# A change to a kernel

A Trainium2 kernel in raw Bass. Each change is traced through the code before it is run; then its result is given, and at the end why.

## The inputs

From the reference program:

~~~python
kernel_name = 'mk_cond_resid_d2_seqx_r4_fb6a28'
~~~

The reference program's inputs, by name, type and shape:

~~~text
x: float32 [4, 512, 256]
cond_1024: float32 [4, 256]
L0_cond_w_q: float32 [256, 256]
L0_cond_b_q: float32 [256]
L0_cond_w_k: float32 [256, 256]
L0_cond_b_k: float32 [256]
L0_cond_w_v: float32 [256, 256]
L0_cond_b_v: float32 [256]
L0_cond_w_o: float32 [256, 256]
L0_cond_b_o: float32 [256]
L0_cond_w_f1: float32 [256, 1024]
L0_cond_b_f1: float32 [1024]
L0_cond_w_f2: float32 [1024, 256]
L0_cond_b_f2: float32 [256]
L0_cond_w_ada: float32 [256, 1536]
L0_cond_b_ada: float32 [1536]
L1_cond_Wx: float32 [256, 1024]
L1_cond_Wh: float32 [256, 1024]
L1_cond_b: float32 [1024]
~~~

## The kernel

This version passes the check below. Parts that the changes do not touch are left out, as marked.

~~~python
import math
from contextlib import ExitStack
import numpy as np
import concourse.bass as bass
from concourse import mybir
F32 = mybir.dt.float32
F16 = mybir.dt.float16
I32 = mybir.dt.int32
ALU = mybir.AluOpType
ACT = mybir.ActivationFunctionType
AX = mybir.AxisListType
B, T, D, H, FF, P = 4, 512, 256, 16, 1024, 128
HD = D // H
KD = D // P
KF = FF // P
NB = T // P
NT = B * NB
HP = H // 2
GC = 4 * D // P
EPS, LN_EPS = 1e-7, 1e-6
MAX_TANH = float(np.float32(1.0 - 1e-5))
REACH = float(np.arctanh(np.float64(MAX_TANH)))
def _beta(a, b):
    return math.exp(math.lgamma(a) + math.lgamma(b) - math.lgamma(a + b))
HEAD = _beta(HD / 2, 0.5) / _beta(D / 2, 0.5)
TINY = 1e-30
QK_UP = 256.0
V_UP = 4096.0
H_UP = 2.0 ** 14
SERIES_BELOW = 0.01
class Chain:
    def __init__(self, eng, sem, held, per_round):
        self.eng, self.sem, self.held, self.per_round, self.base, self.n = eng, sem, held, per_round, 0, 0
    def round(self, number):
        self.base, self.n = (number - 1) * self.per_round, 0
    def link(self, ins):
        self.n += 1
        ins.then_inc(self.sem, 1)
        self.eng.wait_ge(self.sem, self.base + self.n)
        self.eng.sem_inc(self.held, 1)
    def full(self):
        assert self.n == self.per_round, (self.n, self.per_round)
NUMBERS = 1100
PAIR_SLOTS = 2 * HP
LEAD = 4
ATT = B * PAIR_SLOTS + LEAD
HEADS, HEADS_SUM, HEADS_ROOT, WHOLE, PROJECT = 0, 1, 2, 3, 4
SQUARES = PROJECT + 3
TANH, SCALE, SUM, LOG, NORM = SQUARES + 5, SQUARES + 7, SQUARES + 8, SQUARES + 13, SQUARES + 16
ROUND = 16
HIDDEN, HIDDEN_SLOTS = NORM + 2, 6
SECOND = tuple(HIDDEN + HIDDEN_SLOTS * 2 * (p + 1) for p in range(2))
GATES = (HIDDEN + HIDDEN_SLOTS * B, SECOND[1] + 6)
def bass_hyperbolic_block_then_lstm(nc, x, cond, w_q, b_q, w_k, b_k, w_v, b_v, w_o, b_o, w_f1, b_f1, w_f2, b_f2,
                                    w_ada, b_ada, w_x, w_h, b_l, out):
    ctx = ExitStack()
    with ctx:
        def sb(name, shape, dt=F32):
            return ctx.enter_context(nc.sbuf_tensor(name, shape, dt))
        def sem(name):
            return ctx.enter_context(nc.semaphore(name))
# ... lines 62 to 64 left out
        wx = sb("wx", [P, KD, 4 * D])
        wh16 = sb("wh16", [P, 2, KD, 4 * D], F16)
        bo = sb("bo", [P, D])
        bf1 = sb("bf1", [P, FF])
# ... lines 69 to 72 left out
        ident = sb("ident", [P, P])
        ident16 = sb("ident16", [P, P], F16)
        ones = sb("ones", [P, P])
        adac = sb("adac", [P, 6 * KD, B])
        gates = sb("gates", [P, 2, B, D])
        cst = sb("cst", [P, 3, NT])
        xs = sb("xs", [P, 2, B, D])
        qhl = sb("qhl", [P, NT, H, 2 * HD], F16)
        kT = sb("kT", [P, B, HP, T], F16)
        vs = sb("vs", [P, B, NB, H, 2 * HD + 1], F16)
        xsq = sb("xsq", [P, NT])
        kap = sb("kap", [P, NT + 1])
        kmn = sb("kmn", [P, NT + 1])
        hs = sb("hs", [P, KD, B, P])
        arena = sb("arena", [P, 2, P * GC * B])
        xw = arena[:, :, :].rearrange("p a (t g b) -> p (a t) g b", g=GC, b=B)
        flat = arena[:, :, :].rearrange("p a n -> p (a n)")
        wada = flat[:, 0:KD * 6 * D].rearrange("p (k n) -> p k n", k=KD)
        xin = flat[:, KD * 6 * D:KD * 6 * D + (NT + 1) * D].rearrange("p (t d) -> p t d", d=D)
        weights = sb("weights", [P, 2, 2, NB, 2 * P], F16)
        wh = weights[:, :, :, :, :].rearrange("p a b c d -> p (a b c d)").bitcast(F32).rearrange("p (k n) -> p k n", k=KD)
        place = sb("place", [P, 4 * B * D])
        wqkv = place[:, 0:1536].rearrange("p (k a d) -> p k a d", k=KD, a=3)
        bqkv = place[:, 1536:2304].rearrange("p (a d) -> p a d", a=3)
        lin = place[:, 2304:3072].rearrange("p (a d) -> p a d", a=3)
        qk = place[:, 3072:3584].rearrange("p (a d) -> p a d", a=2)
        o4, a4, ga4, x24 = (place[:, i * B * D:(i + 1) * B * D].rearrange("p (b d) -> p b d", b=B) for i in range(4))
        waste = place[:, 2 * D:4 * D]
        waste2 = place[:, 0:2 * D]
        vlow = place[:, 2 * B * D:2 * B * D + D].rearrange("p (h e) -> p h e", h=H)
        tmp = sb("tmp", [P, FF])
        xn = sb("xn", [P, D])
        uT = sb("uT", [P, 2, KD, P])
        usq = sb("usq", [P, KD, P])
        fT = sb("fT", [P, KF, P])
        v32 = fT[:, 0:D // P, :].rearrange("p c t -> p (c t)").rearrange("p (h e) -> p h e", h=H)
        c0B = fT[:, :, :].rearrange("p c t -> p (c t)").rearrange("p (k b t) -> p k b t", k=KD, b=B)
        words = sb("words", [P, H * 2 * HD])
        stack = words[:].bitcast(F16).rearrange("p (h a e) -> p h a e", h=H, a=2)
        spare = words[:, 0:D]
        qbd = sb("qbd", [P, HP, 2 * P], F16)
        sc = sb("sc", [P, NUMBERS])
        c0 = xn[0:B, :]
        c0T = sb("c0T", [P, KD, B])
        h0c = sb("h0c", [P, GC, B])
        mv6 = sb("mv6", [P, 6])
        mv = sb("mv", [P, NT, 2])
        mv4 = sb("mv4", [P, B, 2])
        ot = place[:, B * D:2 * B * D]
        big1 = sb("big1", [P, 8])
        h16 = sb("h16", [P, KD, B, 2], F16)
        gA = sb("gA", [P, 16])
        gF = sb("gF", [P, 8])
        gO = sb("gO", [P, 8])
        h32 = sb("h32", [P, KD * B])
        tA = sb("tA", [P, 16])
        tO = sb("tO", [P, 8])
        oU = sb("oU", [P, 8])
        cmul = sb("cmul", [P, 8, 3])
        cadd = sb("cadd", [P, 8, 3])
        cnew = sb("cnew", [P, 8, 3])
        tC = sb("tC", [P, 8])
        unit = sb("unit", [P, GC])
        psum = ctx.enter_context(nc.psum_tensor("psum", [P, 8, 512], F32))
        bank = [psum[:, i, :] for i in range(8)]
        pF, pO, pA = bank[5], bank[6], bank[7]
        def x_tile(j, b):
            return xs[:, j % 2, b, :] if isinstance(j, int) else xs[:, bass.ds(j % 2, 1), b, :].rearrange("p o d -> p (o d)")
        def tile_of(t, b):
            if isinstance(b, int):
                return t[:, b]
            part = t[:, bass.ds(b, 1)]
            return part.rearrange("p o a b c -> p (o a) b c") if len(t.shape) == 5 else part.rearrange("p o a b -> p (o a) b")
        def sums(h, n=1):
            w, at_ = 2 * HD + 1, h % (H // 2)
            return bank[2 + 2 * (h // (H // 2))][:, at_ * w:(at_ + n) * w]
        def half_words(i):
            return bank[i].bitcast(F16)
        names = """achain ada_s adap c0t c0t_s consts dinit gp gp_s h0_s h0p held hsc l_A l_F l_O l_c l_cc l_gA
            l_gF l_gO l_h32 l_hi l_hs l_ig l_init l_lo l_oU l_tA l_tC l_tF l_tO l_x l_x0 ld_b ld_c ld_h ld_w
            ld_x0 ld_x1 ld_x2 ld_x3 ld_xs ln1 ln1z lnr o_T o_d o_free o_s p_ct p_f p_fq p_vh p_vl t_S0 t_S1 t_e0 t_e1 t_l0 t_l1 p_h p_h2 p_hk p_kT p_kc p_lin p_ln p_mm p_n p_ns
            p_qk p_r p_s1 p_s2 p_sq p_ss p_su p_uT p_usq p_v p_xT p_xn pchain pk st1 t_AV t_E t_L t_S t_X
            t_XT t_XX t_Xc t_a t_a2 t_ab t_ab2 t_ar t_ar2 t_f t_f1 t_fT t_fc t_fs t_ga t_ga2 t_km t_lh t_m1
            t_m2 t_mo t_n t_n3 t_nm t_ns t_o t_oT t_oc t_op t_q t_qT t_qc t_r t_r4 t_r2 t_rh t_s1 t_s6 t_sf t_so
            t_sq t_sqf t_ss t_st t_th t_th2 t_tot t_uT t_us t_w t_w2 t_x2 t_x3 t_xT t_xa t_xa2 t_xc t_xn
            t_xw t_z vchain wmax""".split()
        s = {n: sem("s_" + n) for n in names}
        def hold(eng, name, value):
            eng.wait_ge(s[name], value)
            eng.sem_inc(s["held"], 1)
        at = {}
        def num(name, w=1):
            if name not in at:
                at[name] = (sum(v[1] for v in at.values()), w)
                assert sum(v[1] for v in at.values()) <= NUMBERS
            o, w = at[name]
            return sc[:, o:o + w]
        HALF_DOWN, HALF_UP, DOWN = 0, 1, 2
        def power(ch, dst, src, which, w):
            ch.link(nc.gpsimd.tensor_tensor(dst, src, cst[:, which, 0:w], ALU.pow))
# ... lines 173 to 211 left out
        def clip(ch, dst, nsq, w, a, b, done=None):
            g = nc.gpsimd
            ch.link(g.tensor_scalar(a, nsq, TINY, None, ALU.max))
            power(ch, b, a, HALF_DOWN, w)
            last = g.tensor_scalar(dst, b, REACH, 1.0, ALU.mult, ALU.min)
            if done is None:
                ch.link(last)
            else:
                last.then_inc(done, 1)
        CHUNK = (0, 1, 6, 7, 2, 3, 4, 5)
        UNIT = (0.5,) * 2 + (1.0,) * 2 + (0.5,) * 4
        GATE_BANKS = ((pA, 0, 4, "l_A"), (pF, 4, 2, "l_F"), (pO, 6, 2, "l_O"))
        def gate_cols(bk, n, r):
            return bk[:, r * n * B * 2:(r + 1) * n * B * 2].rearrange("p (c e) -> p c e", e=2)
        WLOADS = 8
        BLOCK_LINKS = 105
        def carried(j, q):
            return (j - 1) * P + q + 1
        def along_attention(eng, j, step, work):
            for i in range(ATT):
                if step:
                    step(carried(j, i), i, i % ROUND)
                for b in range(B):
                    if 0 <= i - b * PAIR_SLOTS < PAIR_SLOTS + LEAD:
                        work(B * j + b, b, i - b * PAIR_SLOTS)
        class Slots:
            def __init__(self, j, step):
                self.j, self.step, self.i = j, step, ATT
            def until(self, slot):
                end = min(ATT + slot, P)
                assert self.i <= end or end == P
                while self.i < end:
                    if self.step:
                        self.step(carried(self.j, self.i), self.i, self.i % ROUND)
                    self.i += 1
            def rest(self):
                self.until(P)
        w32 = [t.rearrange("p (a b c) -> p a b c", a=2, b=NB // 2)
               for t in (tmp[:], fT[:, :, :].rearrange("p c t -> p (c t)"))]
        def low_weights(engine, buf, half):
            kcs = slice(half * NB // 2, (half + 1) * NB // 2)
            return engine.tensor_tensor(weights[:, buf, 1, kcs, :], w32[buf][:, half], weights[:, buf, 0, kcs, :], ALU.subtract)
        block = ctx.enter_context(nc.Block())
        @block.sync
        def _(sp):
            sp.dma_start(c0, cond).then_inc(s["ld_c"], 16)
            for j in range(NB):
                sp.dma_start(xin[:, B * j:B * (j + 1), :], x[:, j * P:(j + 1) * P, :].rearrange("b p d -> p b d")).then_inc(s[f"ld_x{j}"], 16)
            for i, w in enumerate((w_q, w_k, w_v)):
                sp.dma_start(wqkv[:, :, i, :], w.rearrange("(k p) n -> p k n", p=P)).then_inc(s["ld_w"], 16)
            sp.dma_start(wo[:], w_o.rearrange("(k p) n -> p k n", p=P)).then_inc(s["ld_w"], 16)
            sp.dma_start(wf1[:], w_f1.rearrange("(k p) n -> p k n", p=P)).then_inc(s["ld_w"], 16)
            sp.dma_start(wf2[:], w_f2.rearrange("(k p) n -> p k n", p=P)).then_inc(s["ld_w"], 16)
            sp.dma_start(wx[:], w_x.rearrange("(k p) n -> p k n", p=P)).then_inc(s["ld_w"], 16)
            sp.dma_start(blc[:], b_l.rearrange("(c p) -> p c", p=P), allow_slow_non_contiguous=True).then_inc(s["ld_w"], 16)
            for j in range(2):
                sp.dma_start(xs[:, j, :, :], x[:, j * P:(j + 1) * P, :].rearrange("b p d -> p b d")).then_inc(s["ld_xs"], 16)
            sp.sem_inc(s["o_free"], 1)
            def out_block(j):
                for b in range(B):
                    sp.wait_ge(s["o_s"], B * j + b + 1)
                    sp.dma_start(out[b, bass.ds(j * P, P), :], ot[:, b * D:(b + 1) * D]).then_inc(s["o_d"], 16)
                sp.wait_ge(s["o_d"], 16 * B * (j + 1))
                sp.sem_inc(s["o_free"], 1)
            with sp.Fori(0, NB - 2) as j:
                out_block(j)
                sp.dma_start(xs[:, bass.ds(j % 2, 1), :, :].rearrange("p o b d -> p (o b) d"),
                             x[:, bass.ds((j + 2) * P, P), :].rearrange("b p d -> p b d")).then_inc(s["ld_xs"], 16)
            with sp.Fori(NB - 2, NB) as j:
                out_block(j)
            sp.wait_ge(s["o_d"], 16 * NT)
        @block.gpsimd
        def _(pool):
# ... lines 285 to 307 left out
            with pool.Fori(0, NT) as k:
# ... lines 309 to 311 left out
                hold(pool, "p_f", k + 1)
                vh, vl = (vs[:, bass.ds(k % B, 1), bass.ds(k // B, 1), :, i * (HD + 1):i * (HD + 1) + HD].rearrange("p o r h e -> p (o r h) e")
                          for i in range(2))
                g.tensor_tensor(v32, lin[:, 2, :].rearrange("p (h e) -> p h e", e=HD),
# ... lines 316 to 321 left out
            def mobius(ch, n, b0, b1, nsq_x, th, ar, ab):
                w = b1 - b0
                N = lambda name: num(name + "w", B)[:, b0:b1]
# ... lines 325 to 344 left out
            def gate_rows(ready, which, j, b0, b1, done):
                for b in range(b0, b1):
                    hold(pool, ready, B * j + b + 1)
                    g.tensor_tensor(ga4[:, b], a4[:, b], gates[:, which, b, :], ALU.mult).then_inc(s[done], 1)
            def pool_block(ch, j):
# ... lines 350 to 359 left out
                gate_rows("t_a", 0, j, 0, B, "t_ga")
                ch.link(g.tensor_copy(num("xqw", B), xsq[:, bass.ds(B * j, B)] if not isinstance(j, int) else xsq[:, 0:B]))
                hold(pool, "t_n", B * n)
                hold(pool, "t_xa", B * n)
# ... lines 364 to 369 left out
                def cut_back(b):
                    hold(pool, "t_ns", B * j + b + 1)
                    c1 = slice(b, b + 1)
                    clip(ch, num("suw", B)[:, c1], num("nuw", B)[:, c1], 1, num("ca"), num("cb"), s["t_fs"])
                cut_back(0)
                cut_back(1)
                for p in range(2):
                    b0, b1 = 2 * p, 2 * p + 2
                    pair = slice(b0, b1)
                    hold(pool, "t_sqf", 2 * (B * j + b1))
                    ch.link(g.tensor_tensor(num("nfw", B)[:, pair], num("nf0w", B)[:, pair], num("nf1w", B)[:, pair], ALU.add))
# ... lines 381 to 395 left out
            pool_block(ch, 0)
            with pool.Fori(1, NB) as j:
                pool_block(ch, j)
        @block.tensor
        def _(pe):
            mm, tr = nc.tensor.matmul, nc.tensor.transpose
            pe.wait_ge(s["consts"], 1)
            pe.wait_ge(s["ld_c"], 16 * 3)
# ... lines 404 to 407 left out
            for c in range(6 * KD):
                for kc in range(KD):
                    last = mm(bank[1][:, c * B:(c + 1) * B], wada[:, kc, c * P:(c + 1) * P], c0T[:, kc, :],
                              start=kc == 0, stop=kc == KD - 1)
            last.then_inc(s["adap"], 1)
            pe.wait_ge(s["pk"], 1)
            tr(bank[6][0:1, 0:P], big1[:, 2:3], ident[:]).then_inc(s["wmax"], 1)
            pe.wait_ge(s["pk"], 2)
            mm(bank[6][:, 256:257], ones[0:1, :], big1[0:1, 4:5], start=True, stop=True).then_inc(s["wmax"], 1)
            for which in range(2):
                for b in range(B):
                    for kc in range(KD):
                        at_ = (which * 3 + 2) * D
                        last = mm(bank[2 + 2 * which + b // 2][:, (b % 2) * D:(b % 2 + 1) * D], c0B[:, kc, b, :],
                                  wada[:, kc, at_:at_ + D], start=kc == 0, stop=kc == KD - 1, skip_group_check=True)
            last.then_inc(s["gp"], 1)
            def norm_x(k, first):
# ... lines 425 to 433 left out
                for c in range(KD):
                    last = mm(bank[1][:, 0:1], usq[:, c, :], ones[:, 0:1], start=c == 0, stop=c == KD - 1)
                last.then_inc(s["p_n"], 1)
                if not first:
                    pe.wait_ge(s["p_lin"], k)
                for i in range(3):
                    for kc in range(KD):
                        last = mm(bank[2 + i][:, 0:D], uT[:, 0, kc, :], wqkv[:, kc, i, :], start=kc == 0, stop=kc == KD - 1)
                last.then_inc(s["p_mm"], 1)
            pe.wait_ge(s["gp_s"], 1)
            pe.wait_ge(s["ld_w"], 16 * WLOADS)
            pe.sem_inc(s["p_kT"], 1)
            norm_x(0, True)
            pe.wait_ge(s["ld_h"], 16)
            for gi, c in enumerate(CHUNK):
                for kc in range(KD):
                    last = mm(bank[6][:, 64 + gi * B:64 + (gi + 1) * B], wh[:, kc, c * P:(c + 1) * P], c0T[:, kc, :],
                              start=kc == 0, stop=kc == KD - 1, skip_group_check=True)
            last.then_inc(s["h0p"], 1)
            with pe.Fori(0, NT) as k:
                norm_x(k + 1, False)
                pe.wait_ge(s["p_hk"], k + 1)
                pe.wait_ge(s["p_kc"], k + 1)
                for hp in range(HP):
                    last = tr(half_words(5)[:, hp * P:(hp + 1) * P],
                              stack[:, 2 * hp:2 * hp + 2, :, :].rearrange("p h a e -> p (h a e)"), ident16[:])
                last.then_inc(s["p_kT"], 1)
            def q_transposed(n):
                pe.wait_ge(s["t_q"], n)
                for hp in range(HP):
                    last = tr(half_words(3)[:, hp * P:(hp + 1) * P],
                              stack[:, 2 * hp:2 * hp + 2, :, :].rearrange("p h a e -> p (h a e)"), ident16[:])
                last.then_inc(s["t_qT"], 1)
            def scores(k, b, hp, half):
                if half == 0 and hp in (0, HP // 2):
                    pe.wait_ge(s["t_qc"], 4 * k + (2 if hp == 0 else 4))
                pe.wait_ge(s[f"t_e{half}"], HP * k + hp + 1)
                for i in range(NB // 2):
                    kc = half * (NB // 2) + i
                    last = mm(bank[half][:, i * 2 * P:(i + 1) * 2 * P],
                              tile_of(kT, b)[:, hp, kc * P:(kc + 1) * P],
                              qbd[:, hp, :], start=True, stop=True, skip_group_check=True)
                last.then_inc(s[f"t_S{half}"], 1)
            def weighted(k, b, hp, e):
                if e == 0:
                    for half in range(2):
                        pe.wait_ge(s[f"t_l{half}"], HP * k + hp + 3)
                    if hp % (HP // 2) == 0:
                        pe.wait_ge(s["t_o"], 2 * k + 1 + hp // (HP // 2))
                h = 2 * hp + e
                for kc in range(NB):
                    for wl in range(2):
                        last = mm(sums(h), weights[:, hp % 2, wl, kc, e * P:(e + 1) * P], tile_of(vs, b)[:, kc, h, :],
                                  start=kc == 0 and wl == 0, stop=kc == NB - 1 and wl == 1, skip_group_check=True)
                if e == 1:
                    last.then_inc(s["t_AV"], 1)
            def pe_attention(k, b, q):
                hp = q // 2
                if 2 <= hp < HP + 2:
                    weighted(k, b, hp - 2, q % 2)
                if hp < HP:
                    scores(k, b, hp, q % 2)
                if q == LEAD + 1:
                    pe.wait_ge(s["t_qc"], 4 * (k + 1))
                    q_transposed(k + 2)
            def pe_project(j, t):
                if 1 <= t <= B:
                    b = t - 1
                    pe.wait_ge(s["t_op"], B * j + b + 1)
                    if b >= 2:
                        pe.wait_ge(s["t_oc"], B * j + b - 1)
                    for c in range(KD):
                        last = tr(bank[b % 2][:, c * P:(c + 1) * P], ga4[:, b, c * P:(c + 1) * P], ident[:])
                    last.then_inc(s["t_oT"], 1)
                if 2 <= t <= B + 1:
                    b = t - 2
                    pe.wait_ge(s["t_oc"], B * j + b + 1)
                    if b == 0:
                        pe.wait_ge(s["t_qc"], 4 * (B * j + B + 1))
                    if b >= 2:
                        pe.wait_ge(s["t_a"], B * j + b - 1)
                    for kc in range(KD):
                        last = mm(bank[3 + b % 2][:, 0:D], uT[:, b % 2, kc, :], wo[:, kc, :], start=kc == 0, stop=kc == KD - 1)
                    last.then_inc(s["t_mo"], 1)
            def pe_norm(n):
                pe.wait_ge(s["t_xn"], n)
                for c in range(KD):
                    last = tr(bank[0][:, c * P:(c + 1) * P], xn[:, c * P:(c + 1) * P], ident[:])
                last.then_inc(s["t_xT"], 1)
            def pe_hidden(n, q, more):
                if q == 0:
                    pe.wait_ge(s["t_us"], n)
                    for c in range(KD):
                        last = mm(bank[2][:, 0:1], usq[:, c, :], ones[:, 0:1], start=c == 0, stop=c == KD - 1)
                    last.then_inc(s["t_nm"], 1)
                if q in (2, 4):
                    half = q // 2 - 1
                    pe.wait_ge(s["t_f1"], 2 * n - 1 + half)
                    for c in range(KF // 2):
                        cc = half * (KF // 2) + c
                        last = tr(bank[2 + half][:, c * P:(c + 1) * P], tmp[:, cc * P:(cc + 1) * P], ident[:])
                    last.then_inc(s["t_fT"], 1)
                for part in ((0,), (1, 2), (3,), (), (), ())[q]:
                    half, kc = part // 2, part % 2
                    last = mm(bank[half][:, :], uT[:, 0, kc, :], wf1[:, kc, half * 512:(half + 1) * 512],
                              start=kc == 0, stop=kc == KD - 1)
                    if kc == KD - 1:
# ... lines 541 to 544 left out
                for kc in ((), (), (), (0, 1, 2), (3,), (4, 5, 6, 7))[q]:
                    if kc == KF // 2:
                        pe.wait_ge(s["t_fc"], 2 * n)
                    last = mm(bank[4][:, 0:D], fT[:, kc, :], wf2[:, kc, :], start=kc == 0, stop=kc == KF - 1)
                if q == 3 and more:
                    pe_norm(n + 1)
                if q == 5:
                    last.then_inc(s["t_m2"], 1)
            def pe_gates_T(n, b):
                pe.wait_ge(s["t_X"], n)
                for c in range(KD):
                    last = tr(bank[4][:, c * P:(c + 1) * P], x24[:, b, c * P:(c + 1) * P], ident[:])
                last.then_inc(s["t_XT"], 1)
            def pe_gates(j, b, half):
# ... lines 559 to 563 left out
                for gi in range(GC // 2):
                    c = CHUNK[half * (GC // 2) + gi]
                    for kc in range(KD):
                        last = mm(bank[half + 2 * (b % 2)][:, gi * P:(gi + 1) * P], wx[:, kc, c * P:(c + 1) * P], uT[:, b % 2, kc, :],
                                  start=kc == 0, stop=kc == KD - 1, skip_group_check=True)
                last.then_inc(s["t_xw"], 1)
                if half == 1 and b % 2 == 0:
                    pe_gates_T(n + 1, b + 1)
            def put_gates(bk, g0, n, first):
                part = (xw[:, first:first + ROUND, g0:g0 + n, :] if isinstance(first, int) else xw[:, bass.ds(first, ROUND), g0:g0 + n, :])
                mm(bk[:, 0:ROUND * n * B * 2].rearrange("p (t c e) -> p t c e", t=ROUND, e=2)[:, :, :, 0], ident[:], part.rearrange("p t g b -> p t (g b)"),
                   start=True, stop=True, skip_group_check=True)
            def put_round(m, first):
                for (bk, g0, n, made), read in zip(GATE_BANKS, ("l_gA", "l_gF", "l_gO")):
                    pe.wait_ge(s[read], m)
                    put_gates(bk, g0, n, first)
            def pe_step(m, r, more=True):
                pe.wait_ge(s["l_lo"], m)
                for bk, g0, n, made in GATE_BANKS:
                    for g in range(n):
                        cols = gate_cols(bk, n, r)[:, g * B:(g + 1) * B, :]
                        for kc in range(KD):
                            for half in range(2):
                                last = mm(cols, wh16[:, half, kc, (g0 + g) * P:(g0 + g + 1) * P], h16[:, kc, :, :],
                                          start=False, stop=g == n - 1 and kc == KD - 1 and half == 1, skip_group_check=True)
                    last.then_inc(s[made], 1)
                if r == ROUND - 1 and more:
                    put_round(m, m % (2 * P))
            def pe_out(j):
                pe.wait_ge(s["l_hs"], P * (j + 1))
                for b in range(B):
                    for kc in range(KD):
                        last = tr(bank[b][:, kc * P:(kc + 1) * P], hs[:, kc, b, :], ident[:])
                    last.then_inc(s["o_T"], 1)
                pe.wait_ge(s["o_s"], B * (j + 1))
            pe.wait_ge(s["p_kc"], NT + 1)
            pe.wait_ge(s["p_vl"], NT)
            pe.wait_ge(s["l_init"], 2)
            q_transposed(1)
            def whole(j, step):
                along_attention(pe, j, step, pe_attention)
                at = Slots(j, step)
                for t in range(B + 2):
                    at.until(PROJECT + t)
                    pe_project(j, t)
                at.until(NORM + 1)
                pe_norm(B * j + 1)
                for b in range(B):
                    for q in range(HIDDEN_SLOTS):
                        at.until(HIDDEN + b * HIDDEN_SLOTS + q)
                        pe_hidden(B * j + b + 1, q, b < B - 1)
                for p in range(2):
                    at.until(GATES[p])
                    if p == 0:
                        pe.wait_ge(s["t_r4"], B * (j + 1) + 1)
                    pe_gates_T(B * j + 2 * p + 1, 2 * p)
                    for i in range(4):
                        at.until(GATES[p] + 1 + i)
                        pe_gates(j, 2 * p + i // 2, i % 2)
                pe.wait_ge(s["t_xc"], 2 * B * (j + 1))
                at.rest()
            pe.sem_inc(s["t_AV"], 2)
            whole(0, None)
            pe.wait_ge(s["l_x0"], 1)
            for bk, g0, n, made in GATE_BANKS:
                put_gates(bk, g0, n, 0)
            with pe.Fori(1, NB) as j:
                whole(j, lambda m, i, r: pe_step(m, r))
                pe_out(j - 1)
            for i in range(P):
                pe_step((NB - 1) * P + 1 + i, i % ROUND, i < P - 1)
            pe_out(NB - 1)
        @block.scalar
        def _(act):
            A = nc.scalar.activation
            act.dma_start(wada, w_ada.rearrange("(k p) n -> p k n", p=P)).then_inc(s["ld_c"], 16)
            act.dma_start(badac[:], b_ada.rearrange("(c p) -> p c", p=P), allow_slow_non_contiguous=True).then_inc(s["ld_c"], 16)
            act.dma_start(wh, w_h.rearrange("(k p) n -> p k n", p=P)).then_inc(s["ld_h"], 16)
            for i, bias in enumerate((b_q, b_k, b_v)):
# ... lines 643 to 653 left out
            def norm_x(k, b, first):
                if not first:
                    act.wait_ge(s["p_xT"], k)
                A(xn[:], xin[:, bass.ds(k, 1), :].rearrange("p o d -> p (o d)") if not first else xin[:, 0, :], ACT.Identity,
                  scale=kap[:, bass.ds(k, 1)] if not first else kap[:, 0:1],
                  bias=kmn[:, bass.ds(k, 1)] if not first else kmn[:, 0:1]).then_inc(s["p_xn"], 1)
                act.wait_ge(s["p_xT"], k + 1)
                for c in range(KD):
                    last = A(uT[:, 0, c, :], bank[0][:, c * P:(c + 1) * P], ACT.Identity,
                             scale=adac[:, KD + c, bass.ds(b, 1)] if not first else adac[:, KD + c, 0:1],
                             bias=adac[:, c, bass.ds(b, 1)] if not first else adac[:, c, 0:1])
                last.then_inc(s["p_uT"], 1)
                act.wait_ge(s["p_uT"], k + 1)
                A(usq[:, :, :], uT[:, 0, :, :], ACT.Square).then_inc(s["p_usq"], 1)
            act.wait_ge(s["ln1"], 1)
            act.wait_ge(s["ada_s"], 1)
            act.sem_inc(s["p_kc"], 1)
            norm_x(0, 0, True)
            with act.Fori(0, NT) as k:
                act.wait_ge(s["p_lin"], k + 1)
                A(tmp[:, 0:3 * D], lin[:, :, :].rearrange("p a d -> p (a d)"), ACT.Square).then_inc(s["p_sq"], 1)
                norm_x(k + 1, (k + 1) % B, False)
                act.wait_ge(s["p_ss"], k + 1)
                A(num("lss", 51), num("ss", 51), ACT.Ln).then_inc(s["p_ln"], 1)
                act.wait_ge(s["p_ln"], k + 1)
                A(num("rss", 51), num("lss", 51), ACT.Exp, scale=-0.5).then_inc(s["p_r"], 1)
                act.wait_ge(s["p_kT"], k + 2)
                A(kT[:, bass.ds(k % B, 1), :, bass.ds(k // B * P, P)].rearrange("p o h t -> p (o h) t"),
                  half_words(5)[:, 0:HP * P].rearrange("p (h t) -> p h t", h=HP), ACT.Copy).then_inc(s["p_kc"], 1)
            def q_blocks(n, e, part):
                act.wait_ge(s["t_qT"], n)
                r, pairs = slice(64 * e, 64 * e + 64), slice(part * HP // 2, (part + 1) * HP // 2)
                A(qbd[r, pairs, e * P:(e + 1) * P],
                  half_words(3)[r, 0:HP * P].rearrange("p (h t) -> p h t", h=HP)[:, pairs, :], ACT.Copy).then_inc(s["t_qc"], 1)
            def exps(k, hp, half):
                n = HP * k + hp + 1
                if half == 0:
                    act.wait_ge(s["t_AV"], n)
                act.wait_ge(s[f"t_l{half}"], n)
                act.wait_ge(s[f"t_S{half}"], n)
                for dst in (w32[hp % 2][:, half], weights[:, hp % 2, 0, half * NB // 2:(half + 1) * NB // 2, :]):
                    last = A(dst.rearrange("p a b -> p (a b)"), bank[half], ACT.Exp, scale=1.0 / (math.sqrt(HD) * QK_UP * QK_UP))
                last.then_inc(s[f"t_e{half}"], 1)
            def act_attention(k, b, q):
                if q % 2 == 1 and q // 2 < HP:
                    exps(k, q // 2, 0)
                if q % 2 == 0 and 1 <= q // 2 <= HP:
                    exps(k, q // 2 - 1, 1)
                if q in (HP + 2, HP + 3):
                    q_blocks(k + 2, q - HP - 2, 0)
                if q in (PAIR_SLOTS + 1, PAIR_SLOTS + 2):
                    q_blocks(k + 2, q - PAIR_SLOTS - 1, 1)
            def act_heads(j):
                act.wait_ge(s["t_o"], 2 * B * (j + 1) + 2)
                A(tmp[:], o4[:, :, :].rearrange("p b d -> p (b d)"), ACT.Square).then_inc(s["t_sq"], 1)
            def act_heads2(j):
                hold(act, "t_ss", j + 1)
                nc.scalar.preload_act_table_set("natural_log_exp_and_others")
                A(num("lh", B * H), num("mh", B * H), ACT.Ln).then_inc(s["t_lh"], 1)
                act.wait_ge(s["t_lh"], j + 1)
                A(num("rh", B * H), num("lh", B * H), ACT.Exp, scale=-0.5).then_inc(s["t_rh"], 1)
                nc.scalar.preload_act_table_set("exp_and_others")
            def act_project(j, t):
                if 1 <= t <= B:
                    b = t - 1
                    act.wait_ge(s["t_oT"], B * j + b + 1)
                    if b >= 2:
                        act.wait_ge(s["t_mo"], B * j + b - 1)
                    A(uT[:, b % 2, :, :].rearrange("p c t -> p (c t)"), bank[b % 2][:, 0:D], ACT.Copy).then_inc(s["t_oc"], 1)
            def act_squares(j, b, ready, ready_g, done):
                if b > 0:
                    act.wait_ge(s[done], B * j + b)
                act.wait_ge(s[ready], B * j + b + 1)
                A(waste2[:, 0:D], a4[:, b], ACT.Square, accum_out=num("n1w", B)[:, b:b + 1])
                act.wait_ge(s[ready_g], B * j + b + 1)
                A(waste2[:, D:2 * D], ga4[:, b], ACT.Square, accum_out=num("n2w", B)[:, b:b + 1]).then_inc(s[done], 1)
            def act_tanh(n, b0, b1, ready, done):
                act.wait_ge(s[ready], n)
                A(num("thw", B)[:, b0:b1], num("arw", B)[:, b0:b1], ACT.Tanh).then_inc(s[done], 1)
            def act_scaled(n, b, ready, src, done):
                act.wait_ge(s[ready], n)
                A(x24[:, b], src, ACT.Copy, scale=num("alw", B)[:, b:b + 1]).then_inc(s[done], 1)
            def act_log(j):
                act.wait_ge(s["t_z"], j + 1)
                A(num(f"L{B}", B), num(f"z{B}", B), ACT.Ln).then_inc(s["t_L"], 1)
                nc.scalar.preload_act_table_set("exp_and_others")
            def act_norm(n, b):
                A(xn[:], x24[:, b], ACT.Identity, scale=num("kapw", B)[:, b:b + 1], bias=num("kmnw", B)[:, b:b + 1]).then_inc(s["t_xn"], 1)
            def act_norm2(n, b):
                act.wait_ge(s["t_xT"], n)
                for c in range(KD):
                    last = A(uT[:, 0, c, :], bank[0][:, c * P:(c + 1) * P], ACT.Identity,
                             scale=adac[:, 4 * KD + c, b:b + 1], bias=adac[:, 3 * KD + c, b:b + 1])
                last.then_inc(s["t_uT"], 1)
                act.wait_ge(s["t_uT"], n)
                A(usq[:, :, :], uT[:, 0, :, :], ACT.Square).then_inc(s["t_us"], 1)
            def f1_square(n, b, half):
                if b > 0 or half > 0:
                    act.wait_ge(s["t_sqf"], 2 * (n - 1) + half)
                act.wait_ge(s["t_f1"], 2 * n - 1 + half)
                A(waste, tmp[:, half * 512:(half + 1) * 512], ACT.Square,
                  accum_out=num(f"nf{half}w", B)[:, b:b + 1]).then_inc(s["t_sqf"], 1)
            def f1_columns(n, half):
                act.wait_ge(s["t_fT"], 2 * n - 1 + half)
                A(fT[:, half * (KF // 2):(half + 1) * (KF // 2), :].rearrange("p c t -> p (c t)"), bank[2 + half],
                  ACT.Copy).then_inc(s["t_fc"], 1)
            def act_hidden(n, b, q, more):
                if q == 2:
                    if more:
                        act_norm(n + 1, b + 1)
                    f1_columns(n, 0)
                if q == 3:
                    f1_square(n, b, 0)
                if q == 4:
                    f1_square(n, b, 1)
                    f1_columns(n, 1)
                if q == 5 and more:
                    act_norm2(n + 1, b + 1)
            def act_gates_T(n, b):
                act.wait_ge(s["t_XT"], n)
                A(uT[:, b % 2, :, :].rearrange("p c t -> p (c t)"), bank[4][:, 0:D], ACT.Copy).then_inc(s["t_Xc"], 1)
            def act_gates(j, b, half):
                n = B * j + b + 1
                act.wait_ge(s["t_xw"], 2 * n - 1 + half)
                for gi in range(GC // 2):
                    gg = half * (GC // 2) + gi
                    dst = (xw[:, bass.ds(j % 2 * P, P), gg, b] if not isinstance(j, int) else xw[:, 0:P, gg, b])
                    last = A(dst, bank[half + 2 * (b % 2)][:, gi * P:(gi + 1) * P], ACT.Identity, scale=unit[:, gg:gg + 1], bias=blc2[:, gg:gg + 1])
                last.then_inc(s["t_xc"], 1)
                if half == 1 and b % 2 == 0:
                    act_gates_T(n + 1, b + 1)
            def act_step(m, i, r):
                act.wait_ge(s["l_gA"], m)
                A(tA[:], gA[:], ACT.Tanh, scale=down).then_inc(s["l_tA"], 1)
                act.wait_ge(s["l_gF"], m)
                A(cmul[:, :, 1], gF[:], ACT.Tanh, scale=down).then_inc(s["l_tF"], 1)
                act.wait_ge(s["l_gO"], m)
                A(tO[:], gO[:], ACT.Tanh, scale=down).then_inc(s["l_tO"], 1)
                act.wait_ge(s["l_c"], m)
                A(tC[:], cnew[:, :, 2], ACT.Tanh, scale=0.5).then_inc(s["l_tC"], 1)
            act.wait_ge(s["l_init"], 2)
            for part in range(2):
                for e in range(2):
                    q_blocks(1, e, part)
            act.sem_inc(s["t_e0"], 1)
            act.sem_inc(s["t_e1"], 1)
            nc.scalar.preload_act_table_set("exp_and_others")
            def whole(j, step):
                along_attention(act, j, step, act_attention)
                at = Slots(j, step)
                at.until(HEADS)
                act_heads(j)
                at.until(HEADS_ROOT)
                act_heads2(j)
                for t in range(1, B + 4):
                    at.until(PROJECT + t)
                    act_project(j, t)
                    if PROJECT + t >= SQUARES and PROJECT + t - SQUARES < B:
                        act_squares(j, PROJECT + t - SQUARES, "t_a", "t_ga", "t_n")
                at.until(TANH)
                act_tanh(j + 1, 0, B, "t_ar", "t_th")
                for b in range(B):
                    at.until(SCALE + b // 2)
                    act_scaled(j + 1, b, "t_ab", x_tile(j, b), "t_w")
                at.until(LOG)
                act_log(j)
                at.until(NORM)
                act.wait_ge(s["t_km"], j + 1)
                act_norm(B * j + 1, 0)
                at.until(NORM + 1)
                act_norm2(B * j + 1, 0)
                def second(p, slot):
                    n, b0 = 2 * j + p + 1, 2 * p
                    if slot in (1, 2):
                        act_squares(j, b0 + slot - 1, "t_a2", "t_ga2", "t_n3")
                    if slot == 4:
                        act_tanh(n, b0, b0 + 2, "t_ar2", "t_th2")
                    if slot == 6:
                        for b in (b0, b0 + 1):
                            act_scaled(n, b, "t_ab2", x24[:, b], "t_w2")
                for b in range(B):
                    for q in range(HIDDEN_SLOTS):
                        slot = HIDDEN + b * HIDDEN_SLOTS + q
                        at.until(slot)
                        act_hidden(B * j + b + 1, b, q, b < B - 1)
                        second(0, slot - SECOND[0])
                for slot in range(GATES[0], GATES[1] + 5):
                    at.until(slot)
                    second(1, slot - SECOND[1])
                    for p in range(2):
                        i = slot - GATES[p]
                        if i == 0:
                            act_gates_T(B * j + 2 * p + 1, 2 * p)
                        if 1 <= i <= 4:
                            act_gates(j, 2 * p + (i - 1) // 2, (i - 1) % 2)
                at.rest()
            whole(0, None)
            down = nc.scalar.alloc_register("down")
            nc.scalar.reg_load(down, big1[0:1, 0:1].bitcast(I32))
            with act.Fori(1, NB) as j:
                whole(j, act_step)
            for i in range(P):
                act_step((NB - 1) * P + 1 + i, None, i % ROUND)
        @block.vector
        def _(v):
            d = nc.vector
            d.memset(qbd[:], 0.0).then_inc(s["l_init"], 1)
            d.memset(vs[:, :, :, :, HD:HD + 1], V_UP).then_inc(s["l_init"], 1)
            d.memset(h16[:], 0.0).then_inc(s["l_lo"], 1)
            d.memset(cmul[:, :, 0], 0.0).then_inc(s["dinit"], 1)
            d.memset(cmul[:, :, 2], 0.5).then_inc(s["dinit"], 1)
            d.memset(cadd[:], 0.0).then_inc(s["dinit"], 1)
            d.memset(xin[:, NT, :], 0.0).then_inc(s["dinit"], 1)
            d.memset(kap[:, NT:], 0.0).then_inc(s["dinit"], 1)
            d.memset(kmn[:, NT:], 0.0).then_inc(s["dinit"], 1)
            v.wait_ge(s["dinit"], 6)
            for k in range(NT):
                if k % B == 0:
                    v.wait_ge(s[f"ld_x{k // B}"], 16)
                d.bn_stats(mv6[:], xin[:, k, :]).then_inc(s["vchain"], 1)
                v.wait_ge(s["vchain"], 2 * k + 1)
                d.bn_aggr(mv[:, k, :], mv6[:]).then_inc(s["vchain"], 1)
                v.wait_ge(s["vchain"], 2 * k + 2)
            d.memset(num("one"), 1.0).then_inc(s["st1"], 1)
            nv = 2 * NT
            def link(ins):
                nonlocal nv
                nv += 1
                ins.then_inc(s["vchain"], 1)
                v.wait_ge(s["vchain"], nv)
            v.wait_ge(s["c0t"], 1)
            d.tensor_copy(c0T[:], bank[0][:, 0:KD * B].rearrange("p (k b) -> p k b", b=B)).then_inc(s["c0t_s"], 1)
            v.wait_ge(s["c0t_s"], 1)
# ... lines 887 to 975 left out
            def q_twice(k):
                for dup in range(2):
                    last = d.tensor_copy(stack[:, :, dup, :], qhl[:, bass.ds(k, 1), :, :].rearrange("p o h e -> p (o h) e"))
                last.then_inc(s["t_q"], 1)
            def dve_attention(k, b, q):
                if 1 <= q // 2 <= HP:
                    hp, half = q // 2 - 1, q % 2
                    v.wait_ge(s[f"t_e{half}"], HP * k + hp + 2)
                    low_weights(d, hp % 2, half).then_inc(s[f"t_l{half}"], 1)
                if q == LEAD:
                    v.wait_ge(s["t_qT"], k + 1)
                    q_twice((k + 1) % NT)
                for half in range(2):
                    if q == (PAIR_SLOTS // 2 + LEAD + 2, PAIR_SLOTS + LEAD - 1)[half]:
                        normalize(k, b, half)
            def normalize(k, b, half):
                heads = slice(half * H // 2, (half + 1) * H // 2)
                three = sums(half * H // 2, H // 2).rearrange("p (h e) -> p h e", e=2 * HD + 1)
                o3 = (o4[:, b] if isinstance(b, int) else o4[:, bass.ds(b, 1), :].rearrange("p o d -> p (o d)")).rearrange("p (h e) -> p h e", e=HD)
                v.wait_ge(s["t_AV"], HP * k + (half + 1) * HP // 2 + 2)
                d.reciprocal(num("rd", H)[:, heads], three[:, :, HD])
                d.tensor_copy(vlow[:, heads, :], three[:, :, HD + 1:]).then_inc(s["t_r"], 1)
# ... lines 998 to 1002 left out
            def dve_heads(j):
                v.wait_ge(s["t_sq"], j + 1)
                d.tensor_reduce(num("ssh", B * H), tmp[:].rearrange("p (h e) -> p h e", e=HD), axis=AX.X, op=ALU.add).then_inc(s["t_s1"], 1)
                v.wait_ge(s["t_s1"], j + 1)
                d.tensor_scalar(num("mh", B * H), num("ssh", B * H), 1.0, None, ALU.max).then_inc(s["t_ss"], 1)
            def dve_whole(j):
                v.wait_ge(s["t_f"], j + 1)
                d.tensor_reduce(num("now", B), num("hc", B * H).rearrange("p (b h) -> p b h", b=B), axis=AX.X, op=ALU.add).then_inc(s["t_tot"], 1)
# ... lines 1011 to 1021 left out
            def dve_dot(j, b, res, ready, done):
                if b > 0:
                    v.wait_ge(s[done], B * j + b)
                v.wait_ge(s[ready], B * j + b + 1)
                d.scalar_tensor_tensor(spare, res, 1.0, ga4[:, b], ALU.mult, ALU.mult,
                                       accum_out=num("xaw", B)[:, b:b + 1]).then_inc(s[done], 1)
            def dve_sum(j, b, ready, done):
                v.wait_ge(s[ready], B * j + b + 1)
                d.scalar_tensor_tensor(x24[:, b], ga4[:, b], num("bew", B)[:, b:b + 1], x24[:, b], ALU.mult, ALU.add).then_inc(s[done], 1)
                v.wait_ge(s[done], B * j + b + 1)
            def dve_stats(j, b):
                d.bn_stats(mv6[:], x24[:, b]).then_inc(s["t_s6"], 1)
                hold(v, "t_s6", B * j + b + 1)
                d.bn_aggr(mv4[:, b, :], mv6[:]).then_inc(s["t_st"], 1)
# ... lines 1036 to 1048 left out
            def dve_step(m, i, r):
# ... lines 1050 to 1071 left out
                d.tensor_copy(cadd[:, :, 0:2], cnew[:, :, 2:3].to_broadcast([P, KD * B, 2])).then_inc(s["l_cc"], 1)
                d.tensor_copy(hs[:, :, :, i:i + 1] if isinstance(i, int) else hs[:, :, :, bass.ds(i, 1)],
                              h32[:].rearrange("p (k b o) -> p k b o", b=B, o=1)).then_inc(s["l_hs"], 1)
            def dve_out(j):
                v.wait_ge(s["o_free"], j + 1)
                v.wait_ge(s["t_XX"], B * (j + 1))
                for b in range(B):
                    v.wait_ge(s["o_T"], j * B + b + 1)
                    d.scalar_tensor_tensor(ot[:, b * D:(b + 1) * D], bank[b][:, 0:D], 1.0 / H_UP, x_tile(j, b),
                                           ALU.mult, ALU.add).then_inc(s["o_s"], 1)
            def whole(j, step):
                along_attention(v, j, step, dve_attention)
                at = Slots(j, step)
                at.until(HEADS_SUM)
                dve_heads(j)
                at.until(WHOLE)
                dve_whole(j)
                for t in range(B + 4):
                    at.until(PROJECT + t)
                    if t < B + 2:
                        dve_project(j, t)
                    if PROJECT + t == SQUARES:
                        v.wait_ge(s["ld_xs"], 16 * (j + 1))
                    if 0 <= PROJECT + t - SQUARES < B:
                        dve_dot(j, PROJECT + t - SQUARES, x_tile(j, PROJECT + t - SQUARES), "t_ga", "t_xa")
                for b in range(B):
                    at.until(SUM + b)
                    dve_sum(j, b, "t_w", "t_x2")
                    dve_stats(j, b)
                def second(p, slot):
                    n, tiles = 2 * j + p + 1, (2 * p, 2 * p + 1)
                    if slot == 0:
                        v.wait_ge(s["t_sf"], n)
                        for b in tiles:
                            v.wait_ge(s["t_r4"], B * j + b + 2)
                            d.scalar_tensor_tensor(a4[:, b], a4[:, b], num("sfw", B)[:, b:b + 1], bf2[:], ALU.mult, ALU.add).then_inc(s["t_a2"], 1)
                    if slot in (1, 2):
                        dve_dot(j, tiles[slot - 1], x24[:, tiles[slot - 1]], "t_ga2", "t_xa2")
                    if slot == 6:
                        for b in tiles:
                            dve_sum(j, b, "t_w2", "t_x3")
                            d.tensor_tensor(x24[:, b], x24[:, b], x_tile(j, b), ALU.add).then_inc(s["t_X"], 1)
                for b in range(B):
                    for q in range(HIDDEN_SLOTS):
                        slot = HIDDEN + b * HIDDEN_SLOTS + q
                        at.until(slot)
                        dve_hidden(B * j + b + 1, b, q)
                        second(0, slot - SECOND[0])
                for slot in range(GATES[0], GATES[1] + 5):
                    at.until(slot)
                    second(1, slot - SECOND[1])
                at.rest()
# ... lines 1124 to 1133 left out
            d.tensor_tensor(xw[:, 0], xw[:, 0], h0c[:], ALU.add).then_inc(s["l_x0"], 1)
            with v.Fori(1, NB) as j:
                whole(j, dve_step)
                dve_out(j - 1)
            for i in range(P):
                dve_step((NB - 1) * P + 1 + i, i, i % ROUND)
            dve_out(NB - 1)
_INS = ["x", "cond_1024"] + [f"L0_cond_{n}" for n in ("w_q", "b_q", "w_k", "b_k", "w_v", "b_v", "w_o", "b_o", "w_f1", "b_f1",
                                                        "w_f2", "b_f2", "w_ada", "b_ada")] + ["L1_cond_Wx", "L1_cond_Wh", "L1_cond_b"]
def kernel(**inputs):
# ... lines 1144 to 1149 left out
    for name in _INS:
        a = _np.ascontiguousarray(inputs[name])
        arrays[f"in_{name}_dram"] = a
        args.append(nc.dram_tensor(f"in_{name}_dram", a.shape, _mybir.dt.from_np(a.dtype), kind="ExternalInput").ap())
    args.append(nc.dram_tensor("out_0_dram", (B, T, D), _mybir.dt.float32, kind="ExternalOutput").ap())
# ... lines 1155 to 1158 left out
~~~

## The check

Each version is built for the chip and then run in the instruction-level simulator with its race detector on. The run must end, and the outputs must be finite and agree with the reference within bounds. A version can fail by a data race, a semaphore race, a deadlock, NaN or inf, wrong values, a read of memory that it has not written, or a refusal by the build. The simulator fills memory that was never written with NaN and refuses most reads of bytes that still belong to an earlier tile.

## Change 1, to the kernel above

~~~diff
--- before.py
+++ after.py
@@ -110,7 +110,7 @@
         words = sb("words", [P, H * 2 * HD])
         stack = words[:].bitcast(F16).rearrange("p (h a e) -> p h a e", h=H, a=2)
         spare = words[:, 0:D]
-        qbd = sb("qbd", [P, HP, 2 * P], F16)
+        qT = sb("qT", [P, HP, P], F16)
         sc = sb("sc", [P, NUMBERS])
         c0 = xn[0:B, :]
         c0T = sb("c0T", [P, KD, B])
@@ -466,13 +466,14 @@
                 last.then_inc(s["t_qT"], 1)
             def scores(k, b, hp, half):
                 if half == 0 and hp in (0, HP // 2):
-                    pe.wait_ge(s["t_qc"], 4 * k + (2 if hp == 0 else 4))
+                    pe.wait_ge(s["t_qc"], 2 * k + (1 if hp == 0 else 2))
                 pe.wait_ge(s[f"t_e{half}"], HP * k + hp + 1)
                 for i in range(NB // 2):
                     kc = half * (NB // 2) + i
-                    last = mm(bank[half][:, i * 2 * P:(i + 1) * 2 * P],
-                              tile_of(kT, b)[:, hp, kc * P:(kc + 1) * P],
-                              qbd[:, hp, :], start=True, stop=True, skip_group_check=True)
+                    for e in range(2):
+                        rows = slice(64 * e, 64 * e + 64)
+                        last = mm(bank[half][:, (2 * i + e) * P:(2 * i + e + 1) * P], tile_of(kT, b)[rows, hp, kc * P:(kc + 1) * P],
+                                  qT[rows, hp, :], start=True, stop=True, skip_group_check=True)
                 last.then_inc(s[f"t_S{half}"], 1)
             def weighted(k, b, hp, e):
                 if e == 0:
@@ -494,7 +495,7 @@
                 if hp < HP:
                     scores(k, b, hp, q % 2)
                 if q == LEAD + 1:
-                    pe.wait_ge(s["t_qc"], 4 * (k + 1))
+                    pe.wait_ge(s["t_qc"], 2 * (k + 1))
                     q_transposed(k + 2)
             def pe_project(j, t):
                 if 1 <= t <= B:
@@ -509,7 +510,7 @@
                     b = t - 2
                     pe.wait_ge(s["t_oc"], B * j + b + 1)
                     if b == 0:
-                        pe.wait_ge(s["t_qc"], 4 * (B * j + B + 1))
+                        pe.wait_ge(s["t_qc"], 2 * (B * j + B + 1))
                     if b >= 2:
                         pe.wait_ge(s["t_a"], B * j + b - 1)
                     for kc in range(KD):
@@ -598,7 +599,7 @@
                 pe.wait_ge(s["o_s"], B * (j + 1))
             pe.wait_ge(s["p_kc"], NT + 1)
             pe.wait_ge(s["p_vl"], NT)
-            pe.wait_ge(s["l_init"], 2)
+            pe.wait_ge(s["l_init"], 1)
             q_transposed(1)
             def whole(j, step):
                 along_attention(pe, j, step, pe_attention)
@@ -680,11 +681,10 @@
                 act.wait_ge(s["p_kT"], k + 2)
                 A(kT[:, bass.ds(k % B, 1), :, bass.ds(k // B * P, P)].rearrange("p o h t -> p (o h) t"),
                   half_words(5)[:, 0:HP * P].rearrange("p (h t) -> p h t", h=HP), ACT.Copy).then_inc(s["p_kc"], 1)
-            def q_blocks(n, e, part):
+            def q_columns(n, part):
                 act.wait_ge(s["t_qT"], n)
-                r, pairs = slice(64 * e, 64 * e + 64), slice(part * HP // 2, (part + 1) * HP // 2)
-                A(qbd[r, pairs, e * P:(e + 1) * P],
-                  half_words(3)[r, 0:HP * P].rearrange("p (h t) -> p h t", h=HP)[:, pairs, :], ACT.Copy).then_inc(s["t_qc"], 1)
+                pairs = slice(part * HP // 2, (part + 1) * HP // 2)
+                A(qT[:, pairs, :], half_words(3)[:, 0:HP * P].rearrange("p (h t) -> p h t", h=HP)[:, pairs, :], ACT.Copy).then_inc(s["t_qc"], 1)
             def exps(k, hp, half):
                 n = HP * k + hp + 1
                 if half == 0:
@@ -699,10 +699,10 @@
                     exps(k, q // 2, 0)
                 if q % 2 == 0 and 1 <= q // 2 <= HP:
                     exps(k, q // 2 - 1, 1)
-                if q in (HP + 2, HP + 3):
-                    q_blocks(k + 2, q - HP - 2, 0)
-                if q in (PAIR_SLOTS + 1, PAIR_SLOTS + 2):
-                    q_blocks(k + 2, q - PAIR_SLOTS - 1, 1)
+                if q == HP + 2:
+                    q_columns(k + 2, 0)
+                if q == PAIR_SLOTS + 1:
+                    q_columns(k + 2, 1)
             def act_heads(j):
                 act.wait_ge(s["t_o"], 2 * B * (j + 1) + 2)
                 A(tmp[:], o4[:, :, :].rearrange("p b d -> p (b d)"), ACT.Square).then_inc(s["t_sq"], 1)
@@ -791,10 +791,9 @@
                 A(tO[:], gO[:], ACT.Tanh, scale=down).then_inc(s["l_tO"], 1)
                 act.wait_ge(s["l_c"], m)
                 A(tC[:], cnew[:, :, 2], ACT.Tanh, scale=0.5).then_inc(s["l_tC"], 1)
-            act.wait_ge(s["l_init"], 2)
+            act.wait_ge(s["l_init"], 1)
             for part in range(2):
-                for e in range(2):
-                    q_blocks(1, e, part)
+                q_columns(1, part)
             act.sem_inc(s["t_e0"], 1)
             act.sem_inc(s["t_e1"], 1)
             nc.scalar.preload_act_table_set("exp_and_others")
@@ -857,7 +856,6 @@
         @block.vector
         def _(v):
             d = nc.vector
-            d.memset(qbd[:], 0.0).then_inc(s["l_init"], 1)
             d.memset(vs[:, :, :, :, HD:HD + 1], V_UP).then_inc(s["l_init"], 1)
             d.memset(h16[:], 0.0).then_inc(s["l_lo"], 1)
             d.memset(cmul[:, :, 0], 0.0).then_inc(s["dinit"], 1)
~~~

### Trace

1. Diff in order.
 - `qbd` [P, HP, 2P] F16 becomes `qT` [P, HP, P] F16, so it shrinks.
 - `scores`: `t_qc` thresholds change. One full-row matmul per key chunk becomes two, on partitions 0:64 and 64:128, both writing `bank[half]`.
 - `pe_attention`, `pe_project`: `t_qc` factor 4 becomes 2.
 - PE and ACT preamble: `l_init` threshold 2 becomes 1.
 - `q_blocks` becomes `q_columns`: one copy over all partitions per part, reading bank 3.
 - `act_attention`: calls at q 10, 11, 17, 18 become calls at 10 and 17.
 - Vector: the memset of `qbd` is removed, and its `l_init` increment with it.

2. Who writes `qT` before the first read? `q_transposed(1)` writes `half_words(3)`, 8 pairs by 128 columns of fp16, 2048 bytes, one bank. ACT waits `t_qT` ≥ 1 and then copies `qT[:, pairs, :]` for pairs 0:4 and 4:8. All 128 partitions and all 8 pairs are covered. No zero blocks are read any more, so the removed memset of `qbd` has no reader left. The copy is ScalarE reading PSUM as 2-byte data and writing SBUF, both legal.

3. Does the `t_qc` counting hold? The preamble gives 2, and each tile k adds 2. Part 0 of the query for tile k is increment 2k+1 and part 1 is 2k+2. Tile 0: `scores` waits 1 at hp=0 and 2 at hp=4. Tile 1: 3 and 4, posted by ACT during tile 0 at q=10 and q=17. Tile 15: 31 and 32, posted during tile 14. `pe_attention` waits 2(k+1) at q=5: for k=0 that is 2, reached in the preamble; for k=7 it is 16 = 2 + 2·7. Thus bank 3 is fully read before the next transpose. `pe_project` at j=0 waits 2·5 = 10 = 2 + 2·4; at j=3, 2·17 = 34 = 2 + 2·16. All counts are reachable, and all increments come from ACT alone, in queue order.

4. Can ACT overwrite `qT` while PE still reads it? In tile k at q=10, `exps(k, 4, 1)` precedes `q_columns(k + 2, 0)` and waits `t_S1` ≥ 8k+5. That count is on the last matmul of hp=4, and the skill's TensorE page has matmuls completing in program order, so pairs 0 to 3 are finished. At q=17 part 1 is written. One slot earlier, `exps(k, 7, 1)` waited `t_S1` ≥ 8k+8, so pairs 4 to 7 are finished. In the overlap, tile k+1 begins `scores` at its q=0 on pair 0, guarded by 2(k+1)+1, and reaches pair 4 only past 2(k+1)+2. No overwrite hazard survives.

5. Does dropping one `l_init` increment expose `vs`? Before, two Vector memsets brought it to 2. Now only `vs[:, :, :, :, HD:HD + 1]` increments it, and both printed waits ask for 1. The order is kept. Waits in left-out lines, if any, cannot be seen.

6. Are the two half products the right numbers? Formerly, output columns i·256 + e·128 held the product of `kT` with a block nonzero only on partitions 64e to 64e+63. Now `(2 * i + e) * P` gives the same columns, with contraction over exactly those rows. For half=0: i=0 gives columns 0:128 and 128:256, i=1 gives 256:384 and 384:512. Both operands begin at partition 0 or both at 64, allowed starts with 64 rows each. Each product is a single start/stop group on disjoint columns, so the `has_written` clearing of one does not harm another, as none accumulates. Values in isolation agree.

7. What orders the two writes into the bank? Take k=0, hp=0, half=0. The sequence is: rows 0:64 into bank 0 columns 0:128, rows 64:128 into columns 128:256, rows 0:64 into 256:384, rows 64:128 into 384:512. Only the last carries `then_inc(s["t_S0"], 1)`; between the four there is no wait. Operands starting at partition 0 use row groups 0 and 1; those at 64 use groups 2 and 3. The row position follows from where the operands start, so e=0 and e=1 are different row tiles. All outputs cover 128 partitions, hence the same four quadrants of one bank.

8. Does TensorE's in-order behaviour close that? The skill's TensorE page says matmuls on distinct row groups run concurrently, with starts about 4 ns apart; program order of starts and ends does not keep them from overlapping in between. A 128-column stream takes tens of ns, so e=0 is still writing when e=1 starts. The skill's PSUM page states that different row tiles may not access one PSUM bank at the same time, that software must synchronise them, and that such writes into one bank × quadrant raise `PSUM_COLLISION` at 4 or more fp32 columns. Disjoint columns do not help, since the restriction is by bank. Here there are 128 columns per matmul.

9. Was this pairing present before? The old `qbd[:, hp, :]` matmul used all 128 rows, one tile over the whole array, so consecutive matmuls had no disjoint row groups. The zero blocks in `qbd` served exactly to keep both heads in one full-height product. The overlap is therefore new, and recurs for each i, half, hp and tile. The waits on `t_e0`, `t_l0` and `t_qc` all stand ahead of the loop and order nothing between its matmuls.

10. Could the neighbours hide it? Before `scores` in the same slot stands `weighted`, into banks 2 or 4, full rows. Nothing stands between the e=0 and e=1 matmuls themselves other than their weight loads, which for a differing row group are pulled ahead. The conflict is first met at the first `scores(0, 0, 0, 0)`, before any output is produced.

11. Weighing: counts, lifetimes, coverage and arithmetic all close. The open item is the unordered pair of writes from row tiles 0 and 64 into `bank[half]`, a PSUM bank conflict. The forecast is a race report at the first scores of the attention. The remaining doubt is whether the check follows concurrency between row tiles on one engine; if it did not, values should agree.

Verdict before the run: it fails with a data race (chance of passing: 13 in 100).

### Result

The version failed with a data race.

~~~text
PsumBankConflict: PSUM bank conflict (core 0): PE WRITE(psum) and the earlier PE WRITE(psum) both use PSUM bank 0, partitions 0-31, and nothing orders them: the earlier instruction is PE instruction #367 and engine PE is only synchronized with PE instructions through #366. PSUM collision: two Tensor Engine matmuls from different row tiles (stationary operands at SBUF partitions 0 and 64, tiling mode 64x128) write the same PSUM bank quadrant (partitions 0-127 and 0-127) without ordering. The PE array runs different row tiles of one tiling mode concurrently; on trn2 this is NRT error 1004 (PSUM_COLLISION) at 4 or more fp32 columns per matmul and silently wrong sums at 1-2 columns.
Prior Instruction I-1585 :  PE Matmult wait:S[s_t_e0]>=1 out=[dt.float32@psum_set:[[4096, 128], [1, 128]]] in=[dt.float16@qT_set:[[1024, 64], [1, 128]], dt.float16@kT_set:[[16384, 64], [1, 128]]] start_tensor_calc=True stop_tensor_calc=True tile_size=(64, 128) tile_position=(0, 0) 
Current Instruction I-1586 :  PE Matmult out=[dt.float32@psum_set+128:[[4096, 128], [1, 128]]] in=[dt.float16@qT_set+65536:[[1024, 64], [1, 128]], dt.float16@kT_set+1048576:[[16384, 64], [1, 128]]] start_tensor_calc=True stop_tensor_calc=True tile_size=(64, 128) tile_position=(64, 0) 
~~~

## Trying a fix

Step 7 found this, with steps 8 and 10: instructions I-1585 and I-1586 are its e=0 and e=1 matmuls, from SBUF partitions 0 and 64, both into PSUM bank 0. Giving each head its own bank keeps the half-height products and needs no wait between them.

~~~diff
--- before.py
+++ after.py
@@ -247,9 +247,9 @@
             def rest(self):
                 self.until(P)
-        w32 = [t.rearrange("p (a b c) -> p a b c", a=2, b=NB // 2)
+        w32 = [t.rearrange("p (a b c) -> p a b c", a=2, b=NB)
                for t in (tmp[:], fT[:, :, :].rearrange("p c t -> p (c t)"))]
         def low_weights(engine, buf, half):
-            kcs = slice(half * NB // 2, (half + 1) * NB // 2)
-            return engine.tensor_tensor(weights[:, buf, 1, kcs, :], w32[buf][:, half], weights[:, buf, 0, kcs, :], ALU.subtract)
+            cols = slice(half * P, (half + 1) * P)
+            return engine.tensor_tensor(weights[:, buf, 1, :, cols], w32[buf][:, half], weights[:, buf, 0, :, cols], ALU.subtract)
         block = ctx.enter_context(nc.Block())
         @block.sync
@@ -469,10 +469,8 @@
                     pe.wait_ge(s["t_qc"], 2 * k + (1 if hp == 0 else 2))
                 pe.wait_ge(s[f"t_e{half}"], HP * k + hp + 1)
-                for i in range(NB // 2):
-                    kc = half * (NB // 2) + i
-                    for e in range(2):
-                        rows = slice(64 * e, 64 * e + 64)
-                        last = mm(bank[half][:, (2 * i + e) * P:(2 * i + e + 1) * P], tile_of(kT, b)[rows, hp, kc * P:(kc + 1) * P],
-                                  qT[rows, hp, :], start=True, stop=True, skip_group_check=True)
+                rows = slice(64 * half, 64 * half + 64)
+                for kc in range(NB):
+                    last = mm(bank[half][:, kc * P:(kc + 1) * P], tile_of(kT, b)[rows, hp, kc * P:(kc + 1) * P],
+                              qT[rows, hp, :], start=True, stop=True, skip_group_check=True)
                 last.then_inc(s[f"t_S{half}"], 1)
             def weighted(k, b, hp, e):
@@ -692,6 +690,6 @@
                 act.wait_ge(s[f"t_l{half}"], n)
                 act.wait_ge(s[f"t_S{half}"], n)
-                for dst in (w32[hp % 2][:, half], weights[:, hp % 2, 0, half * NB // 2:(half + 1) * NB // 2, :]):
-                    last = A(dst.rearrange("p a b -> p (a b)"), bank[half], ACT.Exp, scale=1.0 / (math.sqrt(HD) * QK_UP * QK_UP))
+                for dst in (w32[hp % 2][:, half], weights[:, hp % 2, 0, :, half * P:(half + 1) * P]):
+                    last = A(dst, bank[half].rearrange("p (c t) -> p c t", t=P), ACT.Exp, scale=1.0 / (math.sqrt(HD) * QK_UP * QK_UP))
                 last.then_inc(s[f"t_e{half}"], 1)
             def act_attention(k, b, q):
~~~

Bank 0 now receives scores only from row tile 0 and bank 1 only from row tile 64, four matmuls of 128 columns each. The exponentials and `low_weights` split by head in the same way, so `weighted` finds every element where it did, and all semaphore counts stay. The new risks are the strided outputs into `weights`, a left-out line that uses the old shape of `w32`, and a conflict with full-height writes. These look small. Chance of passing: 87 in 100.

The patched version passed the check.

The run confirms that scores split by head over banks 0 and 1, with the exponentials and `low_weights` split alike, pass the race detector and agree with the reference; the patched version was not run on a chip. The patch cures the fault with no added wait. It keeps `qT` and the half-height matmuls, and gives up only the split of a head pair's scores by key chunk.

## Why change 1 failed

The deciding rule is in the message and on the Trainium skill's PSUM page: different row tiles of one tiling mode run concurrently, so software must order their writes to one bank and quadrant, and disjoint columns do not help. The passing kernel was protected by the full-height product with `qbd[:, hp, :]`. A chip would be harmed too: at 128 columns per matmul the page gives `PSUM_COLLISION`, error 1004 (not run here).

The trace in hindsight. The forecast was right, and by the real cause. Steps 7 and 8 decided it, and they hold. Step 5 left open any `l_init` wait in omitted lines. Step 11 doubted whether the check follows concurrency between row tiles on one engine, and the message settles that it does. The patched version keeps `qT`, the `t_qc` counts and the `l_init` wait of 1 and passes, so those closings stand in the simulator.

To carry over. When a full-height matmul is split into matmuls whose operands start at different partitions, list the row tile and the PSUM bank of each, and compare every two that nothing orders. Two row tiles of one tiling mode writing one bank and quadrant need an ordering between them, even on disjoint columns.
